# A change to a kernel

A Trainium2 kernel in Tile for eight cores. Each change is traced through the code before it is run; then its result is given, and at the end why.

## The inputs

From the reference program:

~~~python
kernel_name = 'mk_seq_preln_d1_jaxref_r4_b1bb38'
~~~

The reference program's inputs, by name, type and shape, before any split over the cores:

~~~text
L0_attn_q_x: bfloat16 [4, 2048, 256]
L0_attn_ln1_w: bfloat16 [256]
L0_attn_ln1_b: bfloat16 [256]
L0_attn_wq: bfloat16 [256, 256]
L0_attn_bq: bfloat16 [256]
L0_attn_wk: bfloat16 [256, 256]
L0_attn_bk: bfloat16 [256]
L0_attn_wv: bfloat16 [256, 256]
L0_attn_bv: bfloat16 [256]
L0_attn_wo: bfloat16 [256, 256]
L0_attn_bo: bfloat16 [256]
L0_attn_ln2_w: bfloat16 [256]
L0_attn_ln2_b: bfloat16 [256]
L0_attn_fc_w: bfloat16 [256, 1024]
L0_attn_fc_b: bfloat16 [1024]
L0_attn_proj_w: bfloat16 [1024, 256]
L0_attn_proj_b: bfloat16 [256]
L0_ffn_gate_w: bfloat16 [8, 256]
L0_ffn_gate_b: bfloat16 [8]
L0_ffn_expert_w: bfloat16 [8, 256, 256]
L0_ffn_expert_b: bfloat16 [8, 256]
~~~

## The kernel

This version passes the check below.

~~~python
import numpy as np
import concourse.bass as bass
from concourse import mybir
BF = mybir.dt.bfloat16
F32 = mybir.dt.float32
U32 = mybir.dt.uint32
ALU = mybir.AluOpType
ACTF = mybir.ActivationFunctionType
AX = mybir.AxisListType
PE = mybir.EngineType.PE
NB = 4
NR = 8
TOK = 256
EPS = 1e-5
BIG = float(2.0 ** 120)
def input_shard_spec():
    return {"L0_attn_q_x": (None, ("core_a", "core_b", "hbm"), None)}
def _pattern():
    pat = np.zeros((128, 2, 8), np.float32)
    for p in range(128):
        b = p % 32 - 16
        if 0 <= b < 8:
            pat[p, 1, b] = 1.0
            pat[p, 0, :] = -BIG
            pat[p, 0, b] = 0.0
    return pat
def kernel(tc, ins, outs):
    nc = tc.nc
    g = {k.replace("L0_", ""): v for k, v in ins.items()}
    x_d = g["attn_q_x"]
    out_d = outs[0]
    V, S, P, T = nc.vector, nc.scalar, nc.gpsimd, nc.tensor
    ident_d = nc.inline_tensor(np.eye(128, dtype=np.float32), name="ident_c")
    pat_d = nc.inline_tensor(_pattern().reshape(128, 16), name="pat_c")
    fT_dram = [nc.dram_tensor(f"fT_s{b}", [4, 128, TOK], BF) for b in range(NB)]
    v_dram = [nc.dram_tensor(f"v_s{b}", [16, 8, 32, 17], BF) for b in range(NB)]
    a_dram = [nc.dram_tensor(f"a_s{b}", [16, 8, 32, 16], BF) for b in range(NB)]
    with (
        tc.sbuf_pool(name="const", bufs=1) as cp,
        tc.sbuf_pool(name="work", bufs=3) as wp,
        tc.sbuf_pool(name="keep", bufs=1) as kp,
        tc.psum_pool(name="ps", bufs=8) as pp,
    ):
        def psum(dt=F32):
            return pp.tile([128, 512 if dt == F32 else 1024], dt, name="ps", tag="ps")
        Y = nc.sync
        xs = [kp.tile([128, 2, 256], BF, name=f"x{b}") for b in range(NB)]
        def load_x(b):
            Y.dma_start(out=xs[b][:], in_=x_d[b, :, :].rearrange("(p t) d -> p t d", t=2))
        identf = cp.tile([128, 128], F32, name="identf")
        pat32 = cp.tile([128, 2, 8], F32, name="pat32")
        wq_s = cp.tile([128, 2, 3, 256], BF, name="wqkv_raw")
        def col(eng, name, k):
            t = cp.tile([128, k], BF, name=name + "_col")
            eng.dma_start(out=t[:], in_=g[name][:].rearrange("(k p) -> p k", p=128))
            return t
        load_x(0)
        S.dma_start(out=pat32[:], in_=pat_d[:, :].rearrange("p (a b) -> p a b", a=2))
        ln1w = col(P, "attn_ln1_w", 2)
        S.dma_start(out=identf[:], in_=ident_d[:, :])
        S.dma_start(out=wq_s[:, :, 0, :], in_=g["attn_wq"][:, :].rearrange("(k p) n -> p k n", p=128))
        load_x(1)
        S.dma_start(out=wq_s[:, :, 1, :], in_=g["attn_wk"][:, :].rearrange("(k p) n -> p k n", p=128))
        ln1b = col(P, "attn_ln1_b", 2)
        Y.dma_start(out=wq_s[:, :, 2, :], in_=g["attn_wv"][:, :].rearrange("(k p) n -> p k n", p=128))
        load_x(2)
        brow = cp.tile([1, 3, 256], BF, name="brow")
        for i, n in enumerate(("bq", "bk", "bv")):
            Y.dma_start(out=brow[:, i, :], in_=g["attn_" + n][:].unsqueeze(0))
        load_x(3)
        pb_bc = cp.tile([128, 256], BF, name="pb_bc")
        P.dma_start(out=pb_bc[:], in_=g["attn_proj_b"][:].partition_broadcast(128))
        wo = cp.tile([128, 2, 256], BF, name="wo")
        Y.dma_start(out=wo[:], in_=g["attn_wo"][:, :].rearrange("(k p) n -> p k n", p=128))
        bo = cp.tile([128, 256], BF, name="bo")
        V.memset(bo[:], 0.0)
        Y.dma_start(out=bo[0:1, :], in_=g["attn_bo"][:].unsqueeze(0))
        ln2w = col(P, "attn_ln2_w", 2)
        ln2b = col(P, "attn_ln2_b", 2)
        fcb = col(P, "attn_fc_b", 8)
        fc_raw = cp.tile([128, 2, 1024], BF, name="fc_raw")
        Y.dma_start(out=fc_raw[:], in_=g["attn_fc_w"][:, :].rearrange("(k p) n -> p k n", p=128))
        pj = cp.tile([128, 8, 256], BF, name="pj")
        ew = cp.tile([128, 8, 2, 256], BF, name="ew_raw")
        gw = cp.tile([8, 256], BF, name="gw")
        gb = cp.tile([1, 8], BF, name="gb")
        eb = cp.tile([128, 8, 256], BF, name="eb")
        P.memset(eb[:], 0.0)
        def late_loads():
            Y.dma_start(out=pj[:], in_=g["attn_proj_w"][:, :].rearrange("(k p) n -> p k n", p=128))
            Y.dma_start(out=gw[:], in_=g["ffn_gate_w"][:, :])
            Y.dma_start(out=gb[:], in_=g["ffn_gate_b"][:].unsqueeze(0))
            Y.dma_start(out=eb[0:1], in_=g["ffn_expert_b"][:, :].unsqueeze(0))
            Y.dma_start(out=ew[:], in_=g["ffn_expert_w"][:, :, :].rearrange("e (k p) d -> p e k d", p=128))
        ones_row = cp.tile([128, 256], BF, name="ones_row")
        V.memset(ones_row[:], 0.0)
        V.memset(ones_row[0:1, :], 1.0)
        ones32 = cp.tile([1, 128], F32, name="ones32")
        V.memset(ones32[:], 1.0)
        neg1 = cp.tile([128, 1], F32, name="neg1")
        V.memset(neg1[:], -1.0)
        expo = cp.tile([128, 4], F32, name="expo")
        V.memset(expo[:, 0:2], -0.5)
        V.memset(expo[:, 2:4], 0.5)
        pat = cp.tile([128, 2, 8], BF, name="pat")
        V.tensor_copy(out=pat[:], in_=pat32[:])
        ident = cp.tile([128, 128], BF, name="ident")
        V.tensor_copy(out=ident[:], in_=identf[:])
        ln1w32 = cp.tile([128, 2], F32, name="ln1w32")
        V.tensor_copy(out=ln1w32[:], in_=ln1w[:])
        QK = [kp.tile([128, 2, 16, 64], BF, name=f"QK{b}") for b in range(NB)]
        vs = [kp.tile([128, 16, 2, 17], BF, name=f"v{b}") for b in range(NB)]
        def fill_pattern(b, eng):
            for i in range(2):
                eng.tensor_copy(
                    out=QK[b][:, i, :, :].rearrange("p h (n a) -> p h n a", n=8),
                    in_=pat[:, i, :].unsqueeze(1).unsqueeze(3).to_broadcast([128, 16, 8, 8]),
                )
            eng.memset(vs[b][:, :, :, 16:17], 1.0)
        wqkv = cp.tile([128, 2, 3, 256], BF, name="wqkv")
        brow2 = cp.tile([128, 3, 256], BF, name="brow2")
        V.memset(brow2[:], 0.0)
        def scale_w(i):
            for k in range(2):
                if i < 1:
                    V.tensor_scalar(out=wqkv[:, k, i], in0=wq_s[:, k, i], scalar1=ln1w32[:, k : k + 1], scalar2=None, op0=ALU.mult)
                else:
                    S.activation(out=wqkv[:, k, i], in_=wq_s[:, k, i], func=ACTF.Copy, scale=ln1w32[:, k : k + 1])
        def brows():
            for i in range(3):
                ps = psum()
                T.matmul(ps[0:1, 0:256], lhsT=ln1b[:, 0:1], rhs=wq_s[:, 0, i, :], start=True, stop=False)
                T.matmul(ps[0:1, 0:256], lhsT=ln1b[:, 1:2], rhs=wq_s[:, 1, i, :], start=False, stop=True)
                V.scalar_tensor_tensor(
                    out=brow2[0:1, i, :], in0=ps[0:1, 0:256], scalar=1.0 if i < 2 else 0.0, in1=brow[:, i, :],
                    op0=ALU.add, op1=ALU.add)
        fcw = cp.tile([128, 2, 1024], BF, name="fcw")
        fcb2 = cp.tile([128, 8], F32, name="fcb2")
        ewT = cp.tile([128, 2, 8, 256], BF, name="ewT")
        gwT = cp.tile([128, 2, 8], F32, name="gwT")
        gb256 = cp.tile([1, 8], F32, name="gb256")
        ln2w32 = cp.tile([128, 2], F32, name="ln2w32")
        def setup_fc():
            V.tensor_copy(out=ln2w32[:], in_=ln2w[:])
            for k in range(2):
                V.tensor_scalar(out=fcw[:, k], in0=fc_raw[:, k], scalar1=ln2w32[:, k : k + 1], scalar2=None, op0=ALU.mult)
            ps = psum()
            for m in range(8):
                for k in range(2):
                    T.matmul(ps[:, m : m + 1], lhsT=fc_raw[:, k, m * 128 : (m + 1) * 128], rhs=ln2b[:, k : k + 1],
                             start=(k == 0), stop=(k == 1))
            V.tensor_tensor(out=fcb2[:], in0=ps[:, 0:8], in1=fcb[:], op=ALU.add)
            ps = psum(BF)
            for k in range(2):
                T.transpose(ps[:, k * 8 : (k + 1) * 8], gw[:, k * 128 : (k + 1) * 128], ident[0:8, 0:8])
            V.tensor_copy(out=gwT[:].rearrange("p k e -> p (k e)"), in_=ps[:, 0:16])
            V.tensor_scalar(out=gb256[:], in0=gb[:], scalar1=float(TOK), scalar2=None, op0=ALU.mult)
        def setup_ew(e2):
            ps = psum(BF)
            pv = ps[:].rearrange("p (e k o) -> p e k o", e=2, k=2)
            for e in range(2):
                for ok in range(2):
                    for dk in range(2):
                        T.transpose(pv[:, e, dk, ok * 128 : (ok + 1) * 128],
                                    ew[:, e2 * 2 + e, ok, dk * 128 : (dk + 1) * 128], ident[:])
            S.copy(out=ewT[:, :, e2 * 2 : e2 * 2 + 2, :].rearrange("p k e o -> p e k o"), in_=pv)
        def stats(src, tag):
            st = wp.tile([128, 2, 6], F32, name="st", tag=tag + "st")
            mv = wp.tile([128, 2, 2], F32, name="mv", tag=tag + "mv", bufs=4)
            for t in range(2):
                V.bn_stats(out=st[:, t, :], in_=src[:, t, :])
            for t in range(2):
                V.bn_aggr(out=mv[:, t, :], in_=st[:, t, :])
            return mv
        def rstd(mv, tag, two=False):
            n = 2 if two else 1
            u = wp.tile([128, n, 2], F32, name="u", tag=tag + "u")
            r = wp.tile([128, n, 2], F32, name="r", tag=tag, bufs=4)
            if two:
                w = wp.tile([128, 2], F32, name="w", tag=tag + "w")
                V.tensor_scalar(out=u[:, 0, :], in0=mv[:, :, 1], scalar1=1.0 + EPS, scalar2=EPS * EPS, op0=ALU.mult, op1=ALU.add)
                V.tensor_scalar(out=w[:], in0=mv[:, :, 1], scalar1=EPS, scalar2=None, op0=ALU.add)
                V.reciprocal(out=w[:], in_=w[:])
                V.tensor_tensor(out=u[:, 1, :], in0=u[:, 0, :], in1=w[:], op=ALU.mult)
            else:
                V.tensor_scalar(out=u[:, 0, :], in0=mv[:, :, 1], scalar1=EPS, scalar2=None, op0=ALU.add)
            P.tensor_tensor(out=r[:], in0=u[:], in1=expo[:, 0 : 2 * n].rearrange("p (a b) -> p a b", b=2), op=ALU.pow)
            return r
        def apply_ln(src, mv, r, z):
            for t in range(2):
                V.tensor_scalar(out=z[:, t, :], in0=src[:, t, :], scalar1=mv[:, t, 0:1], scalar2=r[:, 0, t : t + 1],
                                op0=ALU.subtract, op1=ALU.mult)
        def transp(zz, tag, evac, bufs=3):
            ps = psum(BF)
            pv = ps[:, 0:512].rearrange("p (k c) -> p k c", k=2)
            for t in range(2):
                for k in range(2):
                    T.transpose(pv[:, k, t * 128 : (t + 1) * 128], zz(t, k), ident[:])
            zT = wp.tile([128, 2, 256], BF, name="zT", tag=tag, bufs=bufs)
            evac(zT, pv)
            return zT
        def copyS(o, i):
            S.copy(out=o[:], in_=i)
        def flat(t):
            return t[:].rearrange("p t n -> p (t n)")
        x1s, yTs, gts = [None] * NB, [None] * NB, [None] * NB
        def batch(b):
            mv = stats(xs[b], "a")
            r12 = rstd(mv, "r12", True)
            yield
            if b == 0:
                scale_w(0)
                scale_w(1)
                scale_w(2)
            z = wp.tile([128, 2, 256], BF, name="z", tag="z", bufs=4)
            apply_ln(xs[b], mv, r12, z)
            zT = transp(lambda t, k: z[:, t, k * 128 : (k + 1) * 128], "zT", copyS)
            if b == 0:
                brows()
            yield
            fT = wp.tile([128, 4, 256], BF, name="fT", tag="fT")
            for i in range(2):
                ps = psum()
                for m in range(2):
                    o = ps[:, m * 256 : (m + 1) * 256]
                    for k in range(2):
                        T.matmul(o, lhsT=wqkv[:, k, i, m * 128 : (m + 1) * 128],
                                 rhs=zT[:, k, :].rearrange("p (n j g) -> p j n g", n=8, j=4), start=(k == 0), stop=False)
                    T.matmul(o, lhsT=brow2[:, i, m * 128 : (m + 1) * 128], rhs=ones_row[:, 0:256], start=False, stop=True)
                e = wp.tile([128, 512], BF, name="e", tag="e")
                S.activation(out=e[:], in_=ps[:], func=ACTF.Exp, bias=neg1[:])
                V.scalar_tensor_tensor(out=fT[:, 2 * i : 2 * i + 2, :].rearrange("p m c -> p (m c)"), in0=e[:], scalar=1.0,
                                       in1=ps[:], op0=ALU.min, op1=ALU.max)
                if i == 0:
                    yield
            Y.dma_start(out=fT_dram[b][:, :, :].rearrange("i p c -> p i c"), in_=fT[:])
            yield
            ps = psum()
            for t in range(2):
                o = ps[:, t * 256 : (t + 1) * 256]
                for k in range(2):
                    T.matmul(o, lhsT=zT[:, k, t * 128 : (t + 1) * 128], rhs=wqkv[:, k, 2, :], start=(k == 0), stop=False)
                T.matmul(o, lhsT=ones_row[:, 0:128], rhs=brow2[:, 2, :], start=False, stop=True)
            S.copy(out=vs[b][:, :, :, 0:16].rearrange("p h t e -> p t h e"),
                   in_=ps[:].rearrange("p (t h e) -> p t h e", t=2, h=16))
            Y.dma_start(out=v_dram[b][:].rearrange("h (t n) s e -> (n s) (h t) e", t=2),
                        in_=vs[b][:].rearrange("p h t e -> p (h t) e"))
            yield
            for j in range(4):
                Y.dma_start(
                    out=QK[b][32 * j : 32 * j + 16].rearrange("d i h c -> d (i h) c"),
                    in_=fT_dram[b][:, :, j * 64 : (j + 1) * 64].rearrange("i (h d) c -> d (i h) c", d=16))
            xr = kp.tile([128, 2, 256], BF, name=f"xr{b}")
            P.tensor_tensor(out=xr[:], in0=xs[b][:], in1=pb_bc[:].unsqueeze(1).to_broadcast([128, 2, 256]), op=ALU.add)
            yield
            Vg = wp.tile([128, 32, 17], BF, name="Vg", tag="Vg")
            Y.dma_start(out=Vg[:], in_=v_dram[b][:].rearrange("h n s e -> (h n) s e"))
            yield
            yield
            A = wp.tile([128, 32, 16], BF, name="A", tag="A")
            sms = {}
            def stage1(js, i):
                s_ps = [psum() for j in js]
                for gg in range(4):
                    c0 = i * 4 + gg
                    for j, ps in zip(js, s_ps):
                        T.matmul(ps[:, gg * 128 : (gg + 1) * 128],
                                 lhsT=QK[b][32 * j : 32 * j + 24, 1].rearrange("p h (n a) -> p (h n) a", a=8)[:, :, c0],
                                 rhs=QK[b][32 * j : 32 * j + 24, 0].rearrange("p h (n a) -> p (h n) a", a=8)[:, :, c0], start=True, stop=True,
                                 tile_position=(32 * j, 0))
                for j, ps in zip(js, s_ps):
                    u = j * 2 + i
                    sm = sms[u] = wp.tile([128, 512], BF, name="sm", tag="sm", bufs=6)
                    if j % 2 == 1 and u != 5:
                        V.tensor_scalar(out=sm[:], in0=ps[:], scalar1=0.0, scalar2=None, op0=ALU.max)
                    else:
                        S.activation(out=sm[:], in_=ps[:], func=ACTF.Relu)
            def stage2(u, o_ps):
                for gg in range(4):
                    gi = u * 4 + gg
                    T.matmul(o_ps[:, (gi % 16) * 17 : (gi % 16) * 17 + 17],
                             lhsT=sms[u][:, gg * 128 : (gg + 1) * 128], rhs=Vg[:, gi, :], start=True, stop=True)
            def norm(hf, o_ps):
                ov = o_ps[:, 0 : 16 * 17].rearrange("p (g e) -> p g e", e=17)
                dn = wp.tile([128, 16, 1], F32, name="dn", tag="dn")
                V.tensor_scalar(out=dn[:], in0=ov[:, :, 16:17], scalar1=1e-6, scalar2=None, op0=ALU.add)
                V.reciprocal(out=dn[:], in_=dn[:])
                V.tensor_tensor(out=A[:, hf * 16 : (hf + 1) * 16, :], in0=ov[:, :, 0:16],
                                in1=dn[:].to_broadcast([128, 16, 16]), op=ALU.mult)
            stage1((0, 1), 0)
            yield
            stage1((0, 1), 1)
            o_ps = psum()
            stage2(0, o_ps)
            stage2(2, o_ps)
            yield
            stage1((2, 3), 0)
            stage2(1, o_ps)
            stage2(3, o_ps)
            norm(0, o_ps)
            yield
            stage1((2, 3), 1)
            o_ps = psum()
            stage2(4, o_ps)
            stage2(6, o_ps)
            yield
            stage2(5, o_ps)
            stage2(7, o_ps)
            norm(1, o_ps)
            Y.dma_start(out=a_dram[b][:].rearrange("h n s e -> (h n) s e"), in_=A[:])
            yield
            yield
            at = wp.tile([128, 2, 256], BF, name="at", tag="at")
            for t in range(2):
                Y.dma_start(out=at[:, t, :].rearrange("p (h e) -> p h e", h=16),
                            in_=a_dram[b][:, 4 * t : 4 * t + 4].rearrange("h n s e -> (n s) h e"))
            yield
            yield
            tT = transp(lambda t, k: at[:, t, k * 128 : (k + 1) * 128], "aT", copyS)
            yield
            ps = psum()
            for t in range(2):
                o = ps[:, t * 256 : (t + 1) * 256]
                for k in range(2):
                    T.matmul(o, lhsT=tT[:, k, t * 128 : (t + 1) * 128], rhs=wo[:, k, :], start=(k == 0), stop=False)
                T.matmul(o, lhsT=ones_row[:, 0:128], rhs=bo[:], start=False, stop=True)
            xp = wp.tile([128, 2, 256], BF, name="xp", tag="xp")
            for t in range(2):
                V.scalar_tensor_tensor(out=xp[:, t, :], in0=z[:, t, :], scalar=r12[:, 1, t : t + 1],
                                       in1=ps[:, t * 256 : (t + 1) * 256], op0=ALU.mult, op1=ALU.add)
            mv = stats(xp, "b")
            r = rstd(mv, "r3")
            xs_ = wp.tile([128, 2, 256], BF, name="xs_", tag="xs_")
            P.tensor_tensor(out=xs_[:], in0=xp[:], in1=xr[:], op=ALU.add)
            yield
            hz = wp.tile([128, 2, 256], BF, name="hz", tag="hz")
            apply_ln(xp, mv, r, hz)
            hT = transp(lambda t, k: hz[:, t, k * 128 : (k + 1) * 128], "hT", copyS)
            yield
            gl = wp.tile([128, 8, 256], BF, name="gl", tag="gl")
            for m2 in range(4):
                ps = psum()
                for mm in range(2):
                    m = m2 * 2 + mm
                    for k in range(2):
                        T.matmul(ps[:, mm * 256 : (mm + 1) * 256], lhsT=fcw[:, k, m * 128 : (m + 1) * 128], rhs=hT[:, k, :],
                                 start=(k == 0), stop=(k == 1))
                    S.activation(out=gl[:, m, :], in_=ps[:, mm * 256 : (mm + 1) * 256], func=ACTF.Gelu, bias=fcb2[:, m : m + 1])
                if m2 % 2 == 1:
                    yield
            ps = psum()
            for t in range(2):
                for m in range(8):
                    T.matmul(ps[:, t * 256 : (t + 1) * 256], lhsT=gl[:, m, t * 128 : (t + 1) * 128], rhs=pj[:, m, :],
                             start=(m == 0), stop=(m == 7))
            x1 = x1s[b] = kp.tile([128, 2, 256], BF, name=f"x1_{b}")
            V.tensor_tensor(out=flat(x1), in0=ps[:], in1=flat(xs_), op=ALU.add)
            mv = stats(x1, "c")
            r = rstd(mv, "r4")
            yield
            y = wp.tile([128, 2, 256], BF, name="y", tag="y")
            apply_ln(x1, mv, r, y)
            ys = wp.tile([128, 2], F32, name="ys", tag="ys")
            def evac(o, i):
                for k in range(2):
                    S.activation(out=o[:, k, :], in_=i[:, k, :], func=ACTF.Copy, accum_out=ys[:, k : k + 1])
            yTs[b] = transp(lambda t, k: y[:, t, k * 128 : (k + 1) * 128], "yT", evac, bufs=4)
            yield
            ps = psum()
            for k in range(2):
                T.matmul(ps[0:1, 0:8], lhsT=ys[:, k : k + 1], rhs=gwT[:, k, :], start=(k == 0), stop=(k == 1))
            mine = wp.tile([1, 8], F32, name="mine", tag="mine")
            V.tensor_tensor(out=mine[:], in0=ps[0:1, 0:8], in1=gb256[:], op=ALU.add)
            send_gate(b, mine)
            for _ in range(GATE_SLOTS):
                yield
            ps = psum()
            T.matmul(ps[:, 0:64], lhsT=ones32[:], rhs=every[b][:].rearrange("p r e -> p (r e)"), start=True, stop=True)
            L = wp.tile([128, 8], F32, name="L", tag="L")
            V.tensor_reduce(out=L[:], in_=ps[:, 0:64].rearrange("p (r e) -> p e r", r=8), axis=AX.X, op=ALU.add)
            m8 = wp.tile([128, 8], F32, name="m8", tag="m8")
            V.max(out=m8[:], in_=L[:])
            ix = wp.tile([128, 8], U32, name="ix", tag="ix")
            V.max_index(out=ix[:], in_max=m8[:], in_values=L[:])
            d = wp.tile([128, 1], F32, name="d", tag="d")
            V.tensor_tensor(out=d[:], in0=m8[:, 0:1], in1=m8[:, 1:2], op=ALU.subtract)
            th = wp.tile([128, 1], F32, name="th", tag="th")
            S.activation(out=th[:], in_=d[:], func=ACTF.Tanh, scale=0.5 / 2048.0)
            gt = wp.tile([128, 2], F32, name="gt", tag="gt")
            V.tensor_scalar(out=gt[:, 0:1], in0=th[:], scalar1=0.5, scalar2=0.5, op0=ALU.mult, op1=ALU.add)
            V.tensor_scalar(out=gt[:, 1:2], in0=th[:], scalar1=-0.5, scalar2=0.5, op0=ALU.mult, op1=ALU.add)
            er = [nc.values_load(ix[0:1, r : r + 1], engines=[PE], min_val=0, max_val=7) for r in range(2)]
            yield
            acc = x1
            for r in range(2):
                ps = psum()
                for t in range(2):
                    o = ps[:, t * 256 : (t + 1) * 256]
                    for k in range(2):
                        T.matmul(o, lhsT=yTs[b][:, k, t * 128 : (t + 1) * 128],
                                 rhs=ewT[:, k, bass.ds(er[r], 1), :].rearrange("p e o -> p (e o)"),
                                 start=(k == 0), stop=False)
                    T.matmul(o, lhsT=ones_row[:, 0:128], rhs=eb[:, bass.ds(er[r], 1), :].rearrange("p e o -> p (e o)"),
                             start=False, stop=True)
                G = wp.tile([128, 2, 256], BF, name="G", tag="G")
                S.activation(out=flat(G), in_=ps[:], func=ACTF.Gelu)
                nx = wp.tile([128, 2, 256], BF, name="nx", tag=f"nx{r}")
                V.scalar_tensor_tensor(out=flat(nx), in0=flat(G), scalar=gt[:, r : r + 1], in1=flat(acc),
                                       op0=ALU.mult, op1=ALU.add)
                acc = nx
            send_out(b, acc)
            yield
        GATE_SLOTS = 3
        LAG = 4
        every = [kp.tile([1, 8, 8], F32, name=f"ev{b}") for b in range(NB)]
        recv = [kp.tile([128, 8, 512], BF, name=f"rc{b}") for b in range(NB)]
        extra = {0: [lambda: fill_pattern(0, V)], 3: [lambda: fill_pattern(1, P)], 6: [lambda: fill_pattern(2, P)],
                 9: [lambda: fill_pattern(3, P)], 7: [late_loads], 12: [setup_fc],
                 13: [lambda: setup_ew(0)], 14: [lambda: setup_ew(1)], 15: [lambda: setup_ew(2)], 16: [lambda: setup_ew(3)]}
        ET = mybir.EngineType
        with (
            tc.collective(replica_groups=[list(range(8))], shared_outs=[e[:] for e in every] + [e[:] for e in recv], sems=8) as cc,
            tc.manual_schedule(engines={ET.PE, ET.Activation, ET.DVE, ET.Pool, ET.SP}),
        ):
            def send_gate(b, mine):
                n = cc.remote_dma_broadcast_einops(every[b][:], mine[:], remote_sem=cc.sems[b], repeat="R p e -> S p R e")
                cc.wait_inc(cc.sems[b], n, acquire=[every[b][:]])
            def send_out(b, acc):
                n = cc.remote_dma_broadcast_einops(recv[b][:], flat(acc), remote_sem=cc.sems[4 + b],
                                                   repeat="R p f -> S p R f")
                cc.wait_inc(cc.sems[4 + b], n, acquire=[recv[b][:]])
                Y.dma_start(out=out_d[b, :, :].rearrange("(r p t) d -> p r (t d)", r=8, p=128), in_=recv[b][:])
            gens = [batch(b) for b in range(NB)]
            live = [True] * NB
            slot = 0
            while any(live):
                for b in range(NB):
                    if live[b] and slot >= LAG * b:
                        try:
                            next(gens[b])
                        except StopIteration:
                            live[b] = False
                for f in extra.get(slot, ()):
                    f()
                slot += 1
~~~

## The check

Each version is built for the chip and then run in the instruction-level simulator with its race detector on. The run must end, and the outputs must be finite and agree with the reference within bounds. A version can fail by a data race, a semaphore race, a deadlock, NaN or inf, wrong values, a read of memory that it has not written, or a refusal by the build. The simulator fills memory that was never written with NaN and refuses most reads of bytes that still belong to an earlier tile. Tile gives a tile its slot at its first write; tiles of one tag take their slots in the order in which the code first writes them, while other ready work may be reordered; a deadlock over slots is found when the kernel is built. The race detector takes semaphore waits and drains, with what follows from them, as order. Queue order serves between TensorE's matmuls and transposes, except in the row-tile case below; on another engine it does not order a compute instruction's write after an earlier compute instruction's read, whatever the distance. It also counts as data races, when nothing orders them, two engines on one PSUM bank and 32-partition quadrant, reads included; two matmuls from different row tiles of one tiling mode into one bank and quadrant; and two Pool instructions in which different Q7 cores both read or both write the same 16 partitions, the cores being counted from each operand's start partition. A wait on an engine's compute instruction covers its earlier compute instructions. Most reads of SBUF or PSUM bytes last written under another tensor's name are refused, padding included.

## Change 1, to the kernel above

~~~diff
--- before.py
+++ after.py
@@ -411,7 +411,7 @@
             send_out(b, acc)
             yield
         GATE_SLOTS = 3
-        LAG = 4
+        LAG = 1
         every = [kp.tile([1, 8, 8], F32, name=f"ev{b}") for b in range(NB)]
         recv = [kp.tile([128, 8, 512], BF, name=f"rc{b}") for b in range(NB)]
         extra = {0: [lambda: fill_pattern(0, V)], 3: [lambda: fill_pattern(1, P)], 6: [lambda: fill_pattern(2, P)],
~~~

### Trace

1. The diff has one hunk: `LAG = 4` becomes `LAG = 1`. It alters the condition `slot >= LAG * b`, so batch b starts at slot b, not 4b. The order of instructions on every engine changes. Touched by that order are the rotating tags (`zT`, `Vg`, `sm`, `xs_`, `ps` and others) and the `extra` table, whose slot numbers stay fixed: fills at 0, 3, 6, 9, loads at 7, setup at 12 to 16. No shape or semaphore index changes.

2. Segments, counted by `yield`: 0 stats, 1 `z`/`zT`, 2 and 3 `fT`, 4 `vs` copy and the store to `v_dram`, 5 `QK` load, 6 `Vg` load, 8 to 12 attention, 14 `at`, 16 `tT`, 17 `xs_`, 18 `hT`, 19 and 20 `gl`, 21 `x1`, 22 `yT`, 23 gate, 26 top-2, 27 experts. Batch b now runs segment k at slot k+b.

3. Does `Vg` (3 buffers) close a cycle? Batch 3 writes the fourth one at slot 9 from the SP queue, and batch 0 last reads its own in `stage2(7, o_ps)` at slot 12. Batch 0's own loads were issued at slots 5 and 6, ahead of that DMA. TensorE needs `Vg` of batch 3 only in segment 9, also slot 12 but after batch 0 in the `for b` loop. SP waits, then proceeds.

4. Does `sm` (6 buffers) deadlock? At the start of slot 11 batch 0 holds u=4,6, batch 1 u=1,3, batch 2 u=0,2: six. Batch 0 then writes u=5,7. The freeing reads, `stage2(4, o_ps)` and `stage2(6, o_ps)`, follow on TensorE and need only `sm` already written and a PSUM bank; two score tiles and two `o_ps` make about four of eight. Batch 3's u=0,2 at slot 11 wait for batch 0's `stage2(5, o_ps)` and `stage2(7, o_ps)` at slot 12, which TensorE reaches without them. No cycle.

5. `xs_` (3 buffers): batch 3 writes at slot 20 on Pool, batch 0's reader `in1=flat(xs_)` is at slot 21 on VectorE. That reader needs `gl`, `pj` and earlier Pool results only; batch 3's own `pow` precedes its `xs_` add. `zT`: batch 0 last reads in slot 4, ahead of batch 3's write in the same slot. `gl`: read at 21, fourth write at 22. `at`: read at 16, fourth write at 17. These drain.

6. Are the fills still ahead of their users? `eng.memset(vs[b][:, :, :, 16:17], 1.0)` is the only writer of column 16 of `vs[b]`; the ScalarE copy writes `vs[b][:, :, :, 0:16]`. The store reads all 17: `in_=vs[b][:].rearrange("p h t e -> p (h t) e")`. It sits in segment 4.
   - b=0: store at slot 4, fill at slot 0. In order.
   - b=1: store at slot 5, fill at slot 3. In order.
   - b=2: store at slot 6, fill in slot 6, but `for f in extra.get(slot, ())` runs after the batch loop. The store comes first.
   - b=3: store at slot 7, fill at slot 9. The store comes first.
   In the passing order the stores were at 4, 8, 12 and 16, all after their fills.

7. Could Tile reorder the memset in front? It derives dependencies from traced order, so the later memset is a write after the DMA's read and is held behind it. `vs[2]` is a `kp` tile with its own name and one buffer; nothing else wrote its column 16. The DMA therefore reads 32 unwritten bf16 elements per partition, holding the NaN fill, and sends them to `v_dram[2]`.

8. Downstream, `Vg[..., 16]` would make the denominator `ov[:, :, 16:17]` NaN, then `A`, `x1` and the gate sums for all batch-2 rows. So even an unrefused read ends in NaN.

9. `QK`: batch 2's load is at slot 7, fill at slot 6, in order. Batch 3's load is at slot 8 and `fill_pattern(3, P)` at slot 9 rewrites all 128 partitions, wiping the features to pattern values. That is a second fault, wrong values for batch 3, later than the first.

10. `late_loads` at slot 7 still precedes `setup_fc` at 12, which reads `gw` and `gb`, and `setup_fc` still precedes the first use of `fcw` at slot 19; `setup_ew` at 13 to 16 precedes slot 27. These hold.

11. Ranking: the store of `vs[2]` with its never-written ones column is certain on every schedule and is met first; NaN would follow from it, and the overwritten `QK[3]` comes later. Forecast: failure by a read of unwritten memory, with NaN as the nearest alternative label.

Verdict before the run: it reads memory that it has not written, or goes out of bounds (chance of passing: 3 in 100).

### Result

The version read memory that it had not written, or went out of bounds.

~~~text
concourse.bass_interp.WorkerFailure: Worker process crashed during simulation: 1 (exit code 1), 2 (exit code 1), 3 (exit code 1), 4 (exit code 1), 5 (exit code 1), 6 (exit code 1), 7 (exit code 1), 8 (exit code 1)
Worker 1 raised RuntimeError: Attempt to read data for sbuf tensor v2_173 (id: 41) accessed memory that's partially uninitialized
(The other workers' errors are in this exception's `raised`, and on stderr.)
~~~

## Trying a fix

Steps 6, 7 and 9 found this fault. The message's `v2_173` is `vs[2]`, the slot-6 store ahead of its fill; the other workers' errors are not printed. Moving fills 2 and 3 to slots 4 and 5 also covers `vs[3]` at slot 7 and `QK[3]` at slot 8.

~~~diff
--- before.py
+++ after.py
@@ -415,6 +415,6 @@
         every = [kp.tile([1, 8, 8], F32, name=f"ev{b}") for b in range(NB)]
         recv = [kp.tile([128, 8, 512], BF, name=f"rc{b}") for b in range(NB)]
-        extra = {0: [lambda: fill_pattern(0, V)], 3: [lambda: fill_pattern(1, P)], 6: [lambda: fill_pattern(2, P)],
-                 9: [lambda: fill_pattern(3, P)], 7: [late_loads], 12: [setup_fc],
+        extra = {0: [lambda: fill_pattern(0, V)], 3: [lambda: fill_pattern(1, P)], 4: [lambda: fill_pattern(2, P)],
+                 5: [lambda: fill_pattern(3, P)], 7: [late_loads], 12: [setup_fc],
                  13: [lambda: setup_ew(0)], 14: [lambda: setup_ew(1)], 15: [lambda: setup_ew(2)], 16: [lambda: setup_ew(3)]}
         ET = mybir.EngineType
~~~

Each ones column is now written before its store at slots 4 to 7, and each pattern before its feature load at slots 5 to 8. No tile or byte is added. The remaining risk is a cycle that the early stop hid: `Vg`, `sm` and `xs_` run at their full buffer counts, but every freeing read is reachable on TensorE or VectorE without the blocked write. A pass is likely. Chance of passing: 86 in 100.

The patched version passed the check.

The run confirms that fills at slots 4 and 5 cure the unwritten read with `LAG = 1` kept; the patched version was not run on a chip. Each moved fill stands one slot earlier than it must: by the code, slots 5 and 6 would still precede the stores at 6 and 7 (not run). At slot 4, `fill_pattern(2, P)` comes ahead of batch 0's `xr` add on Pool, an order that the cure does not need. The two moves were not tested apart. The early stop could not have hidden a cycle over tile slots, as the text before the run says: that is found when the kernel is built, and change 1 had been built. Step 9 found the second fault, the overwritten `QK[3]`, not the reported read. `extra` still holds fixed slots, so tying the fill slots to `LAG` is the other place to mend.

## Why change 1 failed

Traced order, taken from the loop, decides the case: a memset traced after a read cannot serve it, and inside one slot `for f in extra.get(slot, ())` comes last. The store in `batch(b)` is at slot 4 + LAG*b. With `LAG = 4` that formula alone kept every store behind the fixed fills; nothing in the code tied the two together.

A chip would be harmed (not run): by the code, leftover SBUF bytes would become the attention denominators' inputs for batches 2 and 3, and no later store repairs `v_dram[2]` or `v_dram[3]`.

The trace in hindsight. The forecast was right. Step 6 decided it, with step 7 for the order of the memset. Step 8 follows the NaN for batch 2 only, while by step 6 `vs[3]` is stored before its fill too. Step 4 rests partly on an estimate, "about four of eight" banks; a deadlock over slots is found when the kernel is built, and this one built, so its conclusion holds.

The failing run settles the unwritten read of `vs[2]`. The NaN path of step 8 and the overwritten `QK[3]` of step 9 were not reached by it. The patched version has neither fault: its fill for b=2 at slot 4 precedes the store at slot 6, and its fill for b=3 at slot 5 precedes both the store at slot 7 and the `QK` load at slot 8. It ran to the end at lag 1, which also bears out the absence of a cycle in steps 3 to 5.

To carry over. When a change moves batches in a slot-driven issue loop, recompute each batch's first read, and each write that must land on top of a fill, against every fill pinned to a fixed slot number, including which comes first inside a shared slot. The first read alone would miss `QK[3]`: its fill at slot 9 precedes the first read at slot 11 but follows the load at slot 8.
